# A change to a kernel

A Trainium2 kernel in raw Bass. Each change is traced through the code before it is run; then its result is given, and at the end why.

## The inputs

From the reference program:

~~~python
kernel_name = 'mk_gnn_preln_d4_gnn_r8_1a58f6'
~~~

The reference program's inputs, by name, type and shape:

~~~text
x: float32 [1250, 512]
src: int32 [40000]
dst: int32 [40000]
edge_attr_20: float32 [40000, 20]
edge_attr_4: float32 [40000, 4]
edge_type_32: int32 [40000]
edge_weight: float32 [40000]
edge_weight1: float32 [40000, 1]
L0_gnn_bases: float32 [8, 512, 512]
L0_gnn_w_comp: float32 [32, 8]
L0_gnn_h_bias: float32 [512]
L1_gnn_W1: float32 [512, 512]
L1_gnn_b1: float32 [512]
L1_gnn_W2: float32 [512, 512]
L1_gnn_b2: float32 [512]
L2_gnn_w_in2f_s: float32 [128, 32]
L2_gnn_w_in2f_v: float32 [128, 32]
L2_gnn_W1: float32 [20, 32]
L2_gnn_b1: float32 [32]
L2_gnn_W2: float32 [32, 192]
L2_gnn_b2: float32 [192]
L2_gnn_w_f2o1_s: float32 [64, 128]
L2_gnn_w_f2o1_v: float32 [64, 128]
L2_gnn_w_f2o2_s: float32 [128, 128]
L2_gnn_w_f2o2_v: float32 [128, 128]
L3_gnn_label: int32 [1]
L3_gnn_W1_l: float32 [512, 512]
L3_gnn_W1_r: float32 [512, 512]
L3_gnn_b1: float32 [512]
L3_gnn_W2_l: float32 [512, 512]
L3_gnn_W2_r: float32 [512, 512]
L3_gnn_b2: float32 [512]
~~~

## The kernel

This version passes the check below. Parts that the changes do not touch are left out, as marked.

~~~python
import concourse.bass as bass
from concourse import mybir
from contextlib import ExitStack
P = 128
NODES, FEAT, EDGES = 1250, 512, 40000
BLOCKS = -(-NODES // P)
LAST = NODES - (BLOCKS - 1) * P
HALF = BLOCKS // 2
KIN = FEAT // P
CHUNKS = 320
REAL_CHUNKS = -(-EDGES // P)
TAIL = EDGES - (REAL_CHUNKS - 1) * P
# ... lines 13 to 15 left out
DSTP = WINDOWS * WIN + 4
# ... lines 17 to 22 left out
QUAD = 4
# ... lines 24 to 34 left out
MSG = 256
# ... lines 36 to 39 left out
NEAR = 31
# ... lines 41 to 53 stand in the diff
assert EDGES // P + BLOCKS <= PLACES
assert (EDGES - (SELF * BLOCKS - 1) * P) // P + BLOCKS <= STEPS * (QUAD - 1) and SELF * BLOCKS <= STEPS
def rows(n):
    return P if n < BLOCKS - 1 else LAST
# ... lines 58 to 60 left out
    def up(self):
        self.n = self.n + 1
        return 1
def graph_layers(nc, src, dst, dst_next, etype, norm, attr, x, bases, w_comp, h_bias, g_w1, g_b1, g_w2, g_b2,
# ... lines 65 to 68 left out
    i32, u16 = mybir.dt.int32, mybir.dt.uint16
    ALU, ACT = mybir.AluOpType, mybir.ActivationFunctionType
    h_rows = nc.dram_tensor("h_rows", (NODES, FEAT), f32).ap()
    x1_rows = nc.dram_tensor("x1_rows", (HALF * P, FEAT), f32).ap()
# ... lines 73 to 75 left out
    with ctx:
        def sb(scope, name, shape, dt):
            return scope.enter_context(nc.sbuf_tensor(name, shape, dt))
        def sem(name):
            return ctx.enter_context(nc.semaphore(name))
        ident = sb(ctx, "ident", [P, P], f32)
        ones = sb(ctx, "ones", [P, P], f32)
# ... lines 83 to 86 left out
        dst_i = sb(ctx, "dst_i", [P, CHUNKS], i32)
# ... lines 88 to 106 left out
        sized_i = sb(ctx, "sized_i", [P, 2], i32)
# ... lines 108 to 116 left out
        part = ExitStack()
# ... lines 118 to 134 left out
        wc_part = sb(part, "wc_part", [P, 3, QUAD * BASES], bf16)
        rel_id = sb(part, "rel_id", [P, 1], f32)
# ... lines 137 to 143 stand in the diff
        win_f, col_id = gath[0:1, 4, 0:CHUNKS], gath[:, 3, 0:P]
        near_hot = gath[:, 0, :].bitcast(bf16)[:, 0:BLOCKS * NEAR_CHUNKS].rearrange("p (s t) -> p s t", s=BLOCKS)
        next_i, rising = gath[:, 2, 0:CHUNKS].bitcast(i32), gath[:, 1, 0:CHUNKS]
        coef_scope.close()
        part = ExitStack()
        cnt = sb(part, "cnt", [P, BLOCKS, DSTP], u16)
# ... lines 150 to 152 left out
        base_t = sb(part, "base_t", [P, KIN, FEAT], f32)
        att = sb(part, "att", [P, 2, QUAD, ROW], f32)
# ... lines 155 to 171 stand in the diff
        shared.close()
        adj = sb(late, "adj", [P, BLOCKS, NODES], f32r)
        xs = sb(late, "xs", [P, BLOCKS, FEAT], f32)
# ... lines 175 to 186 left out
        py = sb(late, "py", [P, 2, QUAD, 2 * HID], f32)
# ... lines 188 to 230 left out
        w1_t = [xt[:, 0, :], xt[:, 1, :], z[:, 3, 4, 0:FEAT], z[:, 3, 5, 0:FEAT]]
        ps_all = ctx.enter_context(nc.psum_tensor("ps", [P, 8, 512], f32))
        ps = [ps_all[:, i, :] for i in range(8)]
# ... lines 234 to 236 left out
        ld_tab, ld_wc, ld_bias, st_h, st_zero, ld_w12, st_u, ld_mp, ld_mq, ld_x1 = semaphores(
            "ld_tab ld_wc ld_bias st_h st_zero ld_w12 st_u ld_mp ld_mq ld_x1")
# ... lines 239 to 242 left out
        ld_xl, ld_xz, ld_xh, st_x = semaphores("ld_xl ld_xz ld_xh st_x")
# ... lines 244 to 248 left out
        const, zero_ok, cnt_in, hit_ok, g_o, ga_o, z_zero, z_zero_a, et_hot, win_out, win_pe, cnt_pe, coef_pe, coef_ok, fit_ok = semaphores(
            "const zero_ok cnt_in hit_ok g_o ga_o z_zero z_zero_a et_hot win_out win_pe cnt_pe coef_pe coef_ok fit_ok")
        src_ok, hot_abs, hot_src = semaphores("src_ok hot_abs hot_src")
        ln_stat, ln_std, ln_rs, ln_h = semaphores("ln_stat ln_std ln_rs ln_h")
        idx_ok, spread_ok, z_pe, z_add = semaphores("idx_ok spread_ok z_pe z_add")
        g_idx, g_gath, g_spread, g_pe, g_add, edges_done = semaphores(
            "g_idx g_gath g_spread g_pe g_add edges_done")
        in_ok, rank_pe, rank_ok, cnt_zero = semaphores("in_ok rank_pe rank_ok cnt_zero")
        hot_ok, a_pe, a_add, ga_hot, ga_pe, ga_add, cnt_done = semaphores(
            "hot_ok a_pe a_add ga_hot ga_pe ga_add cnt_done")
        tile_pe, half_pe, o_free, o_done, att_ok = semaphores(
            "tile_pe half_pe o_free o_done att_ok")
        adj_act, adj_ok, deg_pe, deg_ok, deg_sq, dis_ok, bias_ok, low_ok = semaphores(
            "adj_act adj_ok deg_pe deg_ok deg_sq dis_ok bias_ok low_ok")
# ... lines 263 to 267 left out
        dve_o, act_o = semaphores("dve_o act_o")
        at_free, near_pe, near_ev, node_pe, node_ok = semaphores("at_free near_pe near_ev node_pe node_ok")
        ld_w1, ld_mu, ld_w3, ld_w4, ld_w5, ld_next, split_ok = semaphores("ld_w1 ld_mu ld_w3 ld_w4 ld_w5 ld_next split_ok")
# ... lines 271 to 275 left out
        OCT = 2 * QUAD
        OCTS = REAL_CHUNKS // OCT
        LAST_ORDER = [HALF - 1, 0, 1, 2, 3]
        RANK_QUAD, SLOT_QUAD, SLOT_STEPS = 2, 2 + 2 * BLOCKS, 13
# ... lines 280 to 288 stand in the diff
            return [n for n in range(BLOCKS) if JOINS[n] <= s < JOINS[n] + TILES]
        ORDERED = [(s, n) for s in range(UPPER - KIN) for n in users(s)]
        EARLY_N = len([s for s, n in ORDERED if s < EARLY])
        COUNTED = len(ORDERED) - EARLY_N - COUNT_FROM
# ... lines 293 to 304 stand in the diff
            for i in range(skip, first):
# ... lines 306 to 313 left out
        def message_steps(eng, body, first=-QUAD):
# ... lines 315 to 417 left out
        def _(act):
# ... lines 419 to 422 left out
            def std_of(k, i, n):
                r = rows(n)
                act.wait_ge(ln_stat, BLOCKS * k + i + 1)
                nc.scalar.activation(std[0:r, n:n + 1], mv[0:r, n, 1:2], ACT.Sqrt, bias=epsb[0:r, :]).then_inc(ln_std, 1)
# ... lines 427 to 429 left out
            def evacuate_transposed(q, n):
                r = rows(n)
                act.wait_ge(tr_pe, q + 1)
                nc.scalar.activation(ht[:, :, n * P:n * P + r],
                                     ps[TURN[q % 2]][:, :].rearrange("p (k c) -> p k c", k=KIN)[:, :, 0:r], ACT.Copy)\
                    .then_inc(ht_ok, 1)
# ... lines 436 to 469 left out
            nc.scalar.activation(zero_t, epsb[:, :].to_broadcast([P, ZROW]), ACT.Copy, scale=0.0).then_inc(zero_ok, 1)
            def base_tile(t):
                k, b = tile_of(t) % KIN, tile_of(t) // KIN
                if t >= KIN:
# ... lines 474 to 485 stand in the diff
                for c in range(2):
# ... lines 487 to 490 left out
                nc.scalar.activation(hot_s[:, p % PAIRS, :, :], hot_s[:, p % PAIRS, :, :], ACT.Relu, bias=1.0, scale=-1.0)\
# ... lines 492 to 503 stand in the diff
            act.wait_ge(src_ok, 1)
# ... lines 505 to 524 stand in the diff
                    source_pair(pairs)
# ... lines 526 to 552 stand in the diff
                        act.wait_ge(dis_ok, 1)
# ... lines 554 to 672 left out
        def _(pool):
# ... lines 674 to 712 left out
            def rest_of_program(skip):
                pool.wait_ge(rank_ok, 1)
# ... lines 715 to 726 stand in the diff
                            pool.wait_ge(ld_att[par], loaded)
                        if c == OCT and chunks == 2 * OCT:
                            copy_slots((i + 1) * 2 * OCT, 1 - turn_of)
                        nc.gpsimd.indirect_dma_start(
                            out=slots, out_offset=bass.IndirectOffsetOnAxis(
                                ap=idx_s[0:r, turn_of, c:c + 1], axis=0),
# ... lines 733 to 739 stand in the diff
                scatter_lap(laps, 1, REAL_CHUNKS - laps * 2 * OCT)
                pool.wait_ge(adj_ok, BLOCKS)
# ... lines 742 to 798 left out
        def _(pe):
# ... lines 800 to 814 left out
            for i in range(2 * SLICES):
# ... lines 816 to 822 stand in the diff
# ... lines 823 to 844 left out
            def rank(k):
                if k == 0:
                    mm(ps[7][:, 0:1], ones[0:1, :], fit_f[:, :], start=True, stop=True)
                pe.wait_ge(in_ok, k + 1)
                mm(ps[5][:, 0:CHUNKS], below[:, :], in_blk, start=True, stop=True)
# ... lines 850 to 870 stand in the diff
                elif t == JOINS[n] + TILES - 1:
                    last.then_inc(half_pe, 1)
            with pe.If(fit == 1):
# ... lines 874 to 880 left out
# ... lines 881 to 886 stand in the diff
                        pe.wait_ge(g_spread, c * WINDOWS + k + 1)
                        add_edges(ps[0], 0, spread[:, 0, 0, :, :]).then_inc(g_pe, 1)
            def layers(upper, lower, graph, near):
                def transpose_rows(q, n, vectors=False):
                    r = rows(n)
                    pe.wait_ge(h_row, q + 1)
                    after(pe, ht_ok, ht_of(q) - 1)
                    bank, h = ps[TURN[q % 2]], hr[0:r, q % RING_H, :]
                    for k in range(KIN):
                        part = h[:, k - 1 + P:FEAT:3] if vectors and k else h[:, k * P:(k + 1) * P]
                        last = nc.tensor.transpose(bank[:, k * P:k * P + r], part, ident[0:r, 0:r])
                    last.then_inc(tr_pe, 1)
                def product(p, turned, n, w, ht=ht):
                    r = rows(n)
                    pe.wait_ge(ht_ok, turned)
                    after(pe, split_ok, p - 1)
                    for k in range(KIN):
                        last = mm(ps[6 + p % 2][0:r, :], ht[:, k, n * P:n * P + r], w[k], start=(k == 0), stop=(k == KIN - 1))
                    last.then_inc(lin_pe, 1)
                def aggregate(lap, n, bank, order=range(BLOCKS)):
                    r = rows(n)
                    for i, s in enumerate(order):
# ... lines 909 to 915 stand in the diff
                    last.then_inc(agg_pe, 1)
                def aggregate_turned(lap, i, bank, order=range(BLOCKS)):
                    k, (a, b) = i % KIN, GROUPS[i // KIN]
                    for j, s in enumerate(order):
# ... lines 920 to 926 stand in the diff
# ... lines 927 to 937 left out
                for i in range(BLOCKS + 1):
# ... lines 939 to 951 stand in the diff
# ... lines 952 to 1138 left out
            with pe.If(fit == 1):
                base_products(True, counts_behind)
# ... lines 1141 to 1148 stand in the diff
                    with pe.Fori(0, WINDOWS) as k:
                        pe.wait_ge(ga_hot, c * WINDOWS + k + 1)
                        mm(ps[5][:, 0:AWIN], hot_d[:, 1, 0:P], hot_d[:, 0, 0:AWIN], start=True, stop=True).then_inc(ga_pe, 1)
# ... lines 1152 to 1154 left out
        def _(dve):
            v = nc.vector
            n_v = Count()
            def layernorm(k, src_t, ready, between=None, order=range(BLOCKS)):
                at_stat, at_std = {}, {}
                def stats(i):
                    if i < BLOCKS:
                        n = order[i]
                        ready(n)
                        v.bn_stats(stat6[0:rows(n), n, :], src_t[0:rows(n), n, :]).then_inc(dve_o, n_v.up())
                        at_stat[i] = n_v.n
                    if 1 <= i < BLOCKS + 1:
                        n, r = order[i - 1], rows(order[i - 1])
                        dve.wait_ge(dve_o, at_stat[i - 1])
                        v.bn_aggr(mv[0:r, n, :], stat6[0:r, n, :]).then_inc(ln_stat, 1)
                for i in range(BLOCKS + 3):
                    stats(i)
                    if between:
                        between(i)
                    if 2 <= i < BLOCKS + 2:
                        n, r = order[i - 2], rows(order[i - 2])
                        dve.wait_ge(ln_std, BLOCKS * k + i - 1)
                        v.reciprocal(rstd[0:r, n:n + 1], std[0:r, n:n + 1]).then_inc(dve_o, n_v.up())
                        at_std[i - 2] = n_v.n
                    if 3 <= i < BLOCKS + 3:
                        n, r = order[i - 3], rows(order[i - 3])
                        dve.wait_ge(dve_o, at_std[i - 3])
                        v.scalar_tensor_tensor(nmr[0:r, n:n + 1], mv[0:r, n, 0:1], -1.0, rstd[0:r, n:n + 1],
                                               ALU.mult, ALU.mult).then_inc(ln_rs, 1)
# ... lines 1184 to 1210 left out
            v.tensor_tensor(rising, next_i, dst_i[:, :], ALU.is_ge).then_inc(dve_o, n_v.up())
# ... lines 1212 to 1221 stand in the diff
            v.scalar_tensor_tensor(tmp_a, tmp_a, float(BLOCKS), tmp_i, ALU.mult, ALU.add)\
                .then_inc(dve_o, n_v.up())
            dve.wait_ge(dve_o, n_v.n)
            v.tensor_scalar(acol[:, :], tmp_a, -1.0, float(AWIN), ALU.max, ALU.min).then_inc(cnt_in, 1)
            dve.wait_ge(cnt_pe, 1)
# ... lines 1227 to 1237 left out
            def coefficients(i):
# ... lines 1239 to 1245 left out
                if j and half:
                    c = slice((j - 1) * ETS * QUAD, j * ETS * QUAD)
                    dve.wait_ge(coef_pe, 2 * j)
                    v.tensor_tensor(coef[:, c, :],
                                    ps[(j - 1) % 3][:, 0:ETS * QUAD * BASES].rearrange("p (t b) -> p t b", b=BASES),
                                    norm_f[:, c].unsqueeze(2).broadcast_to([P, ETS * QUAD, BASES]), ALU.mult)\
# ... lines 1252 to 1260 stand in the diff
                    coefficients(i - 3)
# ... lines 1262 to 1271 stand in the diff
            dve.wait_ge(dve_o, n_v.n)
# ... lines 1273 to 1304 left out
            def add_quad(g, par, further, chunks=QUAD, beside_chunk=None):
                w = load4(win_i[0:1, bass.ds(g * QUAD, QUAD)], DSTP - WIN)
                for q in range(chunks):
# ... lines 1308 to 1311 left out
                    if q == 0 and further:
# ... lines 1313 to 1319 stand in the diff
                    v.tensor_scalar(blk_i, src_i[:, :], 7, None, ALU.logical_shift_right).then_inc(dve_o, n_v.up())
                if i == 1:
                    dve.wait_ge(dve_o, n_v.n)
                    v.tensor_copy(blk_f, blk_i).then_inc(dve_o, n_v.up())
# ... lines 1324 to 1330 stand in the diff
                    dve.wait_ge(dve_o, n_v.n)
# ... lines 1332 to 1346 stand in the diff
                    dve.wait_ge(dve_o, n_v.n)
                    v.tensor_scalar(sized_i[:, 1:2], sized_i[:, 0:1], 7, None, ALU.logical_shift_right)\
                        .then_inc(dve_o, n_v.up())
                    v.tensor_tensor(place, place, in_blk, ALU.mult).then_inc(dve_o, n_v.up())
# ... lines 1351 to 1359 left out
            def slot_step(i):
# ... lines 1361 to 1385 left out
                if i == 10:
                    v.tensor_scalar(nth, blk_i, P - 1, 4, ALU.bitwise_and, ALU.logical_shift_left).then_inc(dve_o, n_v.up())
                    v.tensor_scalar(third, chunk, 4, 11, ALU.logical_shift_right, ALU.logical_shift_left).then_inc(dve_o, n_v.up())
                if i == 11:
                    v.tensor_scalar(blk_i, chunk, QUAD * QUAD - 1, None, ALU.bitwise_and).then_inc(dve_o, n_v.up())
# ... lines 1391 to 1396 stand in the diff
                if 0 <= k < BLOCKS:
# ... lines 1398 to 1400 left out
            def all_ranks():
                for i in range(3):
                    rank_begin(i)
# ... lines 1404 to 1410 stand in the diff
                make_hit(par, par)
# ... lines 1412 to 1416 left out
            with dve.If(fit == 1):
                v.memset(turn[:, 0:1], 0.0).then_inc(z_add, 1)
                for par in range(2):
# ... lines 1420 to 1425 stand in the diff
                add_quad(FULL_QUADS - 2, 0, True)
                add_quad(FULL_QUADS - 1, 1, False)
                add_quad(FULL_QUADS, 0, False, REST)
# ... lines 1429 to 1434 stand in the diff
                    with dve.Fori(0, WINDOWS) as k:
# ... lines 1436 to 1438 left out
                        v.tensor_scalar(one_off[:, 0:1], one_off[:, 0:1], -float(WIN), None, ALU.add).then_inc(g_o, 1)
                        v.tensor_tensor(spread[:, 0, 0, :, :],
                                        hit[:, 0, 0, :].unsqueeze(1).broadcast_to([P, BASES, WIN]),
                                        coef[:, bass.ds(c, 1), :].rearrange("p t b -> p (t b)").unsqueeze(2)
                                        .broadcast_to([P, BASES, WIN]), ALU.mult).then_inc(g_spread, 1)
# ... lines 1444 to 1446 left out
                        v.tensor_tensor(zw, zw, ps[0][:, 0:KIN * SPREAD].rearrange("p (k b d) -> p k b d", k=KIN, b=BASES), ALU.add)\
# ... lines 1448 to 1455 stand in the diff
                    .then_inc(hot_ok, 1)
            def count_oct(g, further=OCT, chunks=OCT):
                w = load4(win_i[0:1, bass.ds(g * OCT, OCT)], DSTP - WIN)
                for q in range(chunks):
# ... lines 1460 to 1468 left out
                    if apart == 0 and 0 <= low < 3 * HALF:
# ... lines 1470 to 1487 stand in the diff
                dve.wait_ge(cnt_done, 1)
                v.tensor_tensor(cnt_sum[:, 0:2, :], cnt_sum[:, 0:2, :], cnt_sum[:, 2:4, :], ALU.add).then_inc(cnt_done, 1)
                dve.wait_ge(cnt_done, 2)
                v.tensor_tensor(cnt_sum[:, 0, :], cnt_sum[:, 0, :], cnt_sum[:, 1, :], ALU.add).then_inc(cnt_done, 1)
# ... lines 1492 to 1496 left out
            def layers(graph, near):
                n_v.n = shared_waits
                def lower_part(p, n, scale=None):
                    r = rows(n)
                    bank, up = ps[6 + p % 2][0:r, :], hs[0:r, n, :].bitcast(f32)
                    dve.wait_ge(hi_ok, p + 1)
                    if scale is None:
                        v.tensor_tensor(hl[0:r, n, :], bank, up, ALU.subtract).then_inc(split_ok, 1)
                    else:
                        v.scalar_tensor_tensor(hl[0:r, n, :], bank, scale, up, ALU.mult, ALU.subtract).then_inc(split_ok, 1)
                def scaled(n):
                    return dis[0:rows(n), n:n + 1]
# ... lines 1509 to 1511 left out
                def degrees():
                    dve.wait_ge(deg_pe, 1)
                    v.tensor_copy(deg[:, 0:BLOCKS - 1], ps[7][:, 0:BLOCKS - 1])
                    v.tensor_copy(deg[0:LAST, BLOCKS - 1:BLOCKS], ps[7][0:LAST, BLOCKS - 1:BLOCKS]).then_inc(deg_ok, 1)
                    dve.wait_ge(deg_ok, 1)
                    v.tensor_scalar(inv[:, :], deg[:, :], 1.0, None, ALU.max).then_inc(dve_o, n_v.up())
                    dve.wait_ge(dve_o, n_v.n)
# ... lines 1519 to 1531 stand in the diff
                    if i == 7:
                        dve.wait_ge(deg_sq, 1)
# ... lines 1534 to 1543 stand in the diff
                        v.tensor_copy(graph[:, above, :], cnt[:, above, 0:NODES]).then_inc(dve_o, n_v.up())
# ... lines 1545 to 1555 stand in the diff
                        r = rows(n)
# ... lines 1557 to 1792 left out
def kernel(x, src, dst, edge_attr_20, edge_attr_4, edge_type_32, edge_weight, edge_weight1, L0_gnn_bases, L0_gnn_w_comp,
# ... lines 1794 to 1799 left out
# ... lines 1800 to 1806 stand in the diff
    words = [np.asarray(edge_attr_20), np.asarray(edge_attr_4), np.asarray(edge_weight).reshape(EDGES, 1),
# ... lines 1808 to 1832 left out
~~~

## The check

Each version is built for the chip and then run in the instruction-level simulator with its race detector on. The run must end, and the outputs must be finite and agree with the reference within bounds. A version can fail by a data race, a semaphore race, a deadlock, NaN or inf, wrong values, a read of memory that it has not written, or a refusal by the build. The simulator fills memory that was never written with NaN and refuses most reads of bytes that still belong to an earlier tile. The race detector takes semaphore waits and drains, with what follows from them, as order. Queue order serves between TensorE's matmuls and transposes, except in the row-tile case below; on another engine it does not order a compute instruction's write after an earlier compute instruction's read, whatever the distance. It also counts as data races, when nothing orders them, two engines on one PSUM bank and 32-partition quadrant, reads included; two matmuls from different row tiles of one tiling mode into one bank and quadrant; and two Pool instructions in which different Q7 cores both read or both write the same 16 partitions, the cores being counted from each operand's start partition. A wait on an engine's compute instruction covers its earlier compute instructions. Most reads of SBUF or PSUM bytes last written under another tensor's name are refused, padding included.

## Change 1, to the kernel above

~~~diff
--- before.py
+++ after.py
@@ -41,13 +41,15 @@
 RING_H = 4
 GROUPS = [(0, 3 * P), (3 * P, 6 * P), (6 * P, NODES)]
 TURNED = KIN * len(GROUPS)
-UPPER_FIRST = [9, 5, 6, 7, 8, 0, 1, 2, 3, 4]
-ADJ_ORDER = [9, 0, 5, 1, 6, 2, 7, 3, 8, 4]
+LOWER_FIRST = [4, 0, 1, 2, 3, 5, 6, 7, 8, 9]
+ADJ_ORDER = [4, 5, 0, 6, 1, 7, 2, 8, 3, 9]
 ETS = 8
 SLICES = CHUNKS // QUAD // ETS
 NEAR_CHUNKS, SELF = 94, 8
-DONE_BY = [106, 148, 180, 207, 231]
-JOINS = [0, 20, 26, 52, 52, 84, 84, 84, 84, 84]
+FRONT = 96
+DONE_BY = [35, 55, 73, 90, FRONT]
+SORT_AT, SORT_END = 256, 576
+JOINS = [0, 20, 26, 58, 52, 90, 90, 90, 90, 90]
 BANKS = [4, 5, 6, 3, 4, 0, 1, 2, 3, 4]
 PACK = 1 << 16
 OFFSET = 1 << 24
@@ -137,7 +139,7 @@
         pid = sb(part, "pid", [P, 1], f32)
         pid_i = sb(part, "pid_i", [P, 2], i32)
         inside = sb(part, "inside", [P, 1], f32)
-        near_n = sb(part, "near_n", [P, BLOCKS + 1 + HALF], f32)
+        near_n = sb(part, "near_n", [P, BLOCKS + 2 + HALF], f32)
         near_b = sb(part, "near_b", [1, BLOCKS + 2 + HALF], f32)
         part.close()
         tmp_a, tmp_b, tmp_i = gath[:, 7, 0:CHUNKS], gath[:, 6, 0:CHUNKS], gath[:, 5, 0:CHUNKS].bitcast(i32)
@@ -155,17 +157,19 @@
         part.close()
         z_scope.close()
         cnt_f = cnt[:, :, :].rearrange("p s d -> p (s d)").bitcast(f32)
-        sort_t = base_t[:, :, :].rearrange("p k f -> p (k f)")
         zero_t = att[:, 0, :, :].rearrange("p c w -> p (c w)")
         src_neg = src_i[:, :].bitcast(f32)
-        run_sum, place, blk_f, slot_f, blk_i, in_blk = (sort_t[:, CHUNKS * i:CHUNKS * (i + 1)] for i in range(6))
-        blk_i, in_blk = blk_i.bitcast(i32), in_blk[:, 0:CHUNKS // 2].bitcast(bf16)
-        x_low = [z[:, 2, 0:KIN, m * P:(m + 1) * P] for m in range(HALF)]
-        x_add = [z[:, 1, 0:KIN, m * P:(m + 1) * P] for m in range(HALF)]
-        bias0 = z[:, 2, 5, 0:FEAT]
+        run_sum, place, blk_f, slot_f, blk_i, sixth = (z[:, KIN - 1, b, SORT_AT:SORT_END] for b in range(6))
+        blk_i, in_blk = blk_i.bitcast(i32), sixth[:, 0:CHUNKS // 2].bitcast(bf16)
+        MID = HALF * P
+        def of_upper(k):
+            own = [z[:, k, 0:KIN, MID + m * P:MID + (m + 1) * P] for m in range(HALF - 1)]
+            return own + [z[:, k, KIN:2 * KIN, MID:MID + P]]
+        x_low, x_add = of_upper(2), of_upper(1)
+        bias0 = z[:, 3, 6, MID:MID + FEAT]
         deg_part = [z[:, 3, 0, 0:HALF * P], z[:, 3, 1, 0:NODES - HALF * P]]
         cnt_sum = z[:, 1, 4:7, :].rearrange("p b d -> p (b d)").bitcast(u16)[:, 0:HALF * NODES].rearrange("p (s d) -> p s d", s=HALF)
-        x_high = [z[:, 0, j, 0:FEAT] for j in range(5)]
+        x_high = [z[:, 0, j, MID:MID + FEAT] for j in range(HALF)]
         late = ExitStack()
         shared = ExitStack()
         adj_any = sb(shared, "adj_any", [P, BLOCKS, NODES], f32)
@@ -280,9 +284,11 @@
         CLEARED = BLOCKS * DSTP // 4
         TILES = BASES * KIN
         EARLY, LOWER, UPPER = JOINS[3], JOINS[HALF], JOINS[HALF] + TILES
-        BASE_CHUNK, PER_CHUNK = 4 * (SLOT_QUAD + 4) + 4, (21, 50)
+        RANKED = 4 * (SLOT_QUAD + 4)
+        BEGIN, ALONE = DONE_BY[0] + 5, JOINS[1]
         COUNT_FROM = 8
-        assert JOINS[1] + TILES == EARLY and LOWER == EARLY + TILES and REAL_CHUNKS == OCTS * OCT + 1
+        assert JOINS[2] + TILES == EARLY and LOWER == EARLY + TILES and REAL_CHUNKS == OCTS * OCT + 1
+        assert FRONT % (2 * OCT) == 0 and SORT_END - SORT_AT == CHUNKS and RANKED < FRONT + NEAR_CHUNKS
         def tile_of(s):
             return s % TILES if s < LOWER else s - LOWER
         def users(s):
@@ -293,12 +299,16 @@
         def counted(i):
             return max(0, min(REAL_CHUNKS, (i + 1 - COUNT_FROM) * REAL_CHUNKS // COUNTED))
         def due(c):
-            return max(0, min(EARLY_N, (c + 1 - BASE_CHUNK) * PER_CHUNK[0] // PER_CHUNK[1]))
+            if c < RANKED:
+                return max(0, (c + 1 - BEGIN) * ALONE // (RANKED + 1 - BEGIN))
+            return min(EARLY_N, ALONE + (c + 1 - RANKED) * (EARLY_N - ALONE) // (REAL_CHUNKS - OCT - RANKED))
         def tile_end(s):
             return len([1 for t, n in ORDERED if t <= s]) - EARLY_N - 1
         LOW_OCT, LOW_APART = counted(tile_end(LOWER + 6)) // OCT + 1, 5
         assert LOW_OCT * OCT + 3 * HALF * LOW_APART < REAL_CHUNKS - 2 * OCT
-        assert all(due(DONE_BY[n]) <= ORDERED.index((JOINS[n], n)) for n in range(HALF - 2))
+        def complete(n):
+            return DONE_BY[n] if n == 0 else max(DONE_BY[n], RANKED)
+        assert all(due(complete(n)) <= ORDERED.index((JOINS[n], n)) for n in (0, 1, 2, 4))
         REAL_QUADS = -(-REAL_CHUNKS // QUAD)
         ATT_DONE = [16 * len([t for t in range(REAL_CHUNKS) if t // QUAD % 2 == par]) for par in range(2)]
         def steps(eng, n, first, last, body, skip=0):
@@ -474,12 +484,13 @@
                     act.wait_ge(tile_pe, t - KIN + 1)
                 act.dma_start(base_t[:, k, :], bases[b, k * P:(k + 1) * P, :]).then_inc(ld_base[k], 16)
             def take_block(m):
-                if m < HALF - 1:
+                r, a = rows(HALF + m), (HALF + m) * P
+                if m < HALF - 2:
                     act.wait_ge(half_pe, m + 1)
                 else:
-                    act.wait_ge(tile_pe, LOWER)
-                nc.scalar.activation(x_low[m], ps[BANKS[m]].rearrange("p (a n) -> p a n", a=KIN), ACT.Copy).then_inc(o_free, 1)
-                act.dma_start(x_add[m], x[m * P:(m + 1) * P, :].rearrange("p (a n) -> p a n", a=KIN)).then_inc(ld_xl, 16)
+                    act.wait_ge(tile_pe, JOINS[m] + TILES)
+                nc.scalar.activation(x_low[m][0:r], ps[BANKS[m]][0:r, :].rearrange("p (a n) -> p a n", a=KIN), ACT.Copy).then_inc(o_free, 1)
+                act.dma_start(x_add[m][0:r], x[a:a + r, :].rearrange("p (a n) -> p a n", a=KIN)).then_inc(ld_xl, 16)
             def source_pair(p):
                 if p >= PAIRS:
                     act.wait_ge(a_pe, 2 * (p - PAIRS) + 2)
@@ -492,12 +503,11 @@
                     .then_inc(hot_src, 1)
             act.wait_ge(coef_ok, SLICES)
             act.wait_ge(fit_ok, 1)
-            act.wait_ge(rank_ok, 1)
             for t in range(EARLY + KIN):
                 base_tile(t)
-                if t == JOINS[0] + TILES - 1 + KIN:
-                    take_block(0)
-            take_block(1)
+                for m in range(HALF - 2):
+                    if t == JOINS[m] + TILES - 1 + KIN:
+                        take_block(m)
             act.wait_ge(edges_done, 1)
             nc.scalar.activation(cnt_f[:, 0:CLEARED], epsb[:, :].to_broadcast([P, CLEARED]), ACT.Copy, scale=0.0)\
                 .then_inc(cnt_zero, 1)
@@ -505,20 +515,20 @@
             pairs = 0
             for t in range(EARLY + KIN, UPPER):
                 base_tile(t)
-                if t == JOINS[2] + TILES - 1 + KIN:
-                    take_block(2)
+                if t == EARLY + KIN:
                     for k in range(2):
                         act.dma_start(w1_t[k], g_w1[k * P:(k + 1) * P, :]).then_inc(ld_w1, 16)
                 if t == LOWER - 1 + KIN:
+                    take_block(4)
                     take_block(3)
-                    take_block(4)
                     act.dma_start(bias0, h_bias.to_broadcast([P, FEAT])).then_inc(ld_bias, 16)
                 if LOWER + KIN <= t < LOWER + KIN + 2:
-                    for m in (HALF + 2 * (t - LOWER - KIN), HALF + 2 * (t - LOWER - KIN) + 1):
-                        act.dma_start(x_high[m - HALF], x[m * P:m * P + P, :]).then_inc(ld_xh, 16)
+                    for m in (2 * (t - LOWER - KIN), 2 * (t - LOWER - KIN) + 1):
+                        act.dma_start(x_high[m], x[m * P:(m + 1) * P, :]).then_inc(ld_xh, 16)
                 if t == LOWER + KIN + 2:
-                    m = BLOCKS - 1
-                    act.dma_start(x_high[m - HALF][0:LAST, :], x[m * P:m * P + LAST, :]).then_inc(ld_xh, 16)
+                    m = HALF - 1
+                    act.dma_start(x_high[m], x[m * P:(m + 1) * P, :]).then_inc(ld_xh, 16)
+                if t == UPPER - KIN:
                     for k in range(2, KIN):
                         act.dma_start(w1_t[k], g_w1[k * P:(k + 1) * P, :]).then_inc(ld_w1, 16)
                 while pairs <= REAL_CHUNKS // 2 and 2 * (pairs - PAIRS) + 2 <= counted(tile_end(t - KIN + 1) - 1):
@@ -526,27 +536,31 @@
                     pairs += 1
             assert pairs == REAL_CHUNKS // 2 + 1
             for m in range(HALF):
+                r = rows(HALF + m)
                 act.wait_ge(o_done, m + 1)
-                act.dma_start(x1_rows[m * P:(m + 1) * P, :].rearrange("p (a n) -> p a n", a=KIN), x_low[m]).then_inc(st_x, 16)
+                act.dma_start(x1_rows[m * P:m * P + r, :].rearrange("p (a n) -> p a n", a=KIN), x_low[m][0:r]).then_inc(st_x, 16)
             act.wait_ge(st_x, 16 * HALF)
             act.wait_ge(tile_pe, UPPER - KIN)
-            act.dma_start(xs[:, 0:HALF, :], x1_rows.rearrange("(n p) f -> p n f", p=P)).then_inc(ld_x1, 16)
+            act.wait_ge(cnt_done, 4)
+            full = (HALF - 1) * P
+            act.dma_start(xs[:, HALF:BLOCKS - 1, :], x1_rows[0:full, :].rearrange("(n p) f -> p n f", p=P)).then_inc(ld_x1, 16)
+            act.dma_start(xs[0:LAST, BLOCKS - 1, :], x1_rows[full:full + LAST, :]).then_inc(ld_x1, 16)
             for i in range(BLOCKS + 4):
                 if i < BLOCKS:
-                    std_of(1, i, UPPER_FIRST[i])
+                    std_of(1, i, LOWER_FIRST[i])
                 if 1 <= i < BLOCKS + 1:
-                    n = UPPER_FIRST[i - 1]
+                    n = LOWER_FIRST[i - 1]
                     normed_rows(1, i - 1, n, xs, row_slot(i - 1, n)).then_inc(h_row, 1)
                 if 2 <= i < BLOCKS + 2:
-                    evacuate_transposed(i - 2, UPPER_FIRST[i - 2])
+                    evacuate_transposed(i - 2, LOWER_FIRST[i - 2])
                 if 5 <= i < BLOCKS:
                     act.wait_ge(o_done, BLOCKS)
-                    s = UPPER_FIRST[i - HALF]
+                    s = LOWER_FIRST[i - HALF]
                     nc.scalar.activation(adj[:, s, :], cnt[:, s, 0:NODES], ACT.Copy).then_inc(adj_act, 1)
                 if i == BLOCKS + 2:
                     spread_by_node(0, (0, 1, 2))
                 if i >= 4:
-                    n = UPPER_FIRST[i - 4]
+                    n = LOWER_FIRST[i - 4]
                     if i == 4:
                         act.wait_ge(deg_ok, 1)
                         nc.scalar.activation(dis[:, :], deg[:, :], ACT.Sqrt, bias=1.0).then_inc(deg_sq, 1)
@@ -715,12 +729,12 @@
                 pool.wait_ge(st_zero, 16 * FILLS)
                 def copy_slots(chunk, turn_of):
                     nc.gpsimd.tensor_copy(idx_s[:, turn_of, :], slot_i[:, bass.ds(chunk, QUAD * QUAD)]).then_inc(att_ok, 1)
-                def scatter_lap(i, turn_of, chunks=2 * OCT):
+                def scatter_lap(i, turn_of, chunks=2 * OCT, ends=False):
                     copied = in_reg(pool, i + 1)
                     pool.wait_ge(st_zero, 16 * FILLS)
                     pool.wait_ge(att_ok, copied)
                     for c in range(chunks):
-                        par, r = c // QUAD % 2, P if chunks == 2 * OCT or c < chunks - 1 else TAIL
+                        par, r = c // QUAD % 2, TAIL if ends and c == chunks - 1 else P
                         if c % QUAD == 0:
                             loaded = in_reg(pool, i * 32 + c // OCT * 16 + 16)
                             pool.wait_ge(rank_ok, 1)
@@ -733,7 +747,13 @@
                             in_=att[0:r, par, c % QUAD, :], in_offset=None).then_inc(st_att[par], 16)
                 laps = REAL_CHUNKS // (2 * OCT)
                 copy_slots(0, 0)
-                with pool.Fori(0, laps // 2) as i:
+                front = FRONT // (2 * OCT)
+                with pool.Fori(0, front // 2 - 1) as i:
+                    for turn_of in range(2):
+                        scatter_lap(i * 2 + turn_of, turn_of)
+                scatter_lap(front - 2, 0)
+                scatter_lap(front - 1, 1, ends=True)
+                with pool.Fori(front // 2, laps // 2) as i:
                     for turn_of in range(2):
                         scatter_lap(i * 2 + turn_of, turn_of)
                 scatter_lap(laps - 1, 0)
@@ -816,7 +836,7 @@
                 j, half = i // 2, i % 2
                 if i == BLOCKS:
                     pe.wait_ge(cnt_in, 3)
-                    mm(ps[6][0:1, 1:BLOCKS + 2 + HALF], ones[:, 0:1], near_n[:, :], start=True, stop=True).then_inc(cnt_pe, 1)
+                    mm(ps[6][0:1, 1:BLOCKS + 2 + HALF], ones[:, 0:1], near_n[:, 0:BLOCKS + 1 + HALF], start=True, stop=True).then_inc(cnt_pe, 1)
                 pe.wait_ge(et_hot, i + 1)
                 if i >= 6:
                     pe.wait_ge(coef_ok, j - 2)
@@ -850,21 +870,26 @@
                 mm(ps[6][:, 0:CHUNKS], ones_b[:, :], in_blk, start=True, stop=True).then_inc(rank_pe, 1)
             def product_of(t, n):
                 k, b = tile_of(t) % KIN, tile_of(t) // KIN
-                return mm(ps[BANKS[n]][0:rows(n), :], z[:, k, b, n * P:n * P + rows(n)], base_t[:, k, :],
+                of = (n + HALF) % BLOCKS
+                return mm(ps[BANKS[n]][0:rows(of), :], z[:, k, b, of * P:of * P + rows(of)], base_t[:, k, :],
                           start=(t == JOINS[n]), stop=(t == JOINS[n] + TILES - 1))
             def base_product(i, in_order):
                 t, n = ORDERED[i]
                 if n == users(t)[0]:
                     pe.wait_ge(ld_base[t % KIN], 16 * (t // KIN + 1))
                 if t == JOINS[n]:
-                    if in_order and n < HALF - 2:
-                        pe.wait_ge(z_add, DONE_BY[n] + 1)
+                    if in_order and n in (0, 1, 2, 4):
+                        pe.wait_ge(z_add, complete(n) + 1)
                     elif in_order and n == 3:
                         pe.wait_ge(z_add, REAL_CHUNKS)
                     elif not in_order or n >= HALF:
                         pe.wait_ge(edges_done, 1)
-                    if n >= HALF - 1:
-                        pe.wait_ge(o_free, 1 if n == HALF - 1 else n - HALF + 1)
+                    if n == HALF - 1:
+                        pe.wait_ge(o_free, 1)
+                    if BANKS[n] == BANKS[HALF - 1] and n > HALF:
+                        pe.wait_ge(o_free, HALF - 1)
+                    if BANKS[n] == BANKS[HALF - 2] and n > HALF:
+                        pe.wait_ge(o_free, HALF)
                 last = product_of(t, n)
                 if n == users(t)[-1]:
                     last.then_inc(tile_pe, 1)
@@ -881,6 +906,8 @@
                 for i in range(due(REAL_CHUNKS - 1), EARLY_N):
                     base_product(i, True)
             with pe.Else():
+                for k in range(BLOCKS):
+                    rank(k)
                 with pe.Fori(0, REAL_CHUNKS) as c:
                     with pe.Fori(0, WINDOWS) as k:
                         pe.wait_ge(g_gath, c * 16 + 16)
@@ -909,7 +936,7 @@
                         if n == 0:
                             if lap == 0:
                                 pe.wait_ge(adj_ok, i + 1)
-                            pe.wait_ge(split_ok, lap * BLOCKS + (UPPER_FIRST.index(s) if lap == 0 else i) + 1)
+                            pe.wait_ge(split_ok, lap * BLOCKS + (LOWER_FIRST.index(s) if lap == 0 else i) + 1)
                         for part in (upper, lower):
                             last = mm(bank[0:r, :], graph[0:rows(s), s, n * P:n * P + r], part[0:rows(s), s, :],
                                       start=(i == 0 and part is upper), stop=(i == BLOCKS - 1 and part is lower))
@@ -920,7 +947,7 @@
                         if i == 0:
                             if lap == 0:
                                 pe.wait_ge(adj_ok, j + 1)
-                            pe.wait_ge(split_ok, lap * BLOCKS + (UPPER_FIRST.index(s) if lap == 0 else j) + 1)
+                            pe.wait_ge(split_ok, lap * BLOCKS + (LOWER_FIRST.index(s) if lap == 0 else j) + 1)
                         for part in (upper, lower):
                             last = mm(bank[:, 0:b - a], part[0:rows(s), s, k * P:(k + 1) * P], graph[0:rows(s), s, a:b],
                                       start=(j == 0 and part is upper), stop=(j == BLOCKS - 1 and part is lower))
@@ -939,13 +966,13 @@
                     if i < BLOCKS:
                         if i == 1:
                             pe.wait_ge(o_done, HALF + 1)
-                        transpose_rows(i, UPPER_FIRST[i])
+                        transpose_rows(i, LOWER_FIRST[i])
                     if i == 1:
                         pe.wait_ge(ld_w1, 16 * KIN)
                     if i == 2:
                         pe.wait_ge(deg_ok, 1)
                     if i:
-                        product(i - 1, i, UPPER_FIRST[i - 1], w1_t)
+                        product(i - 1, i, LOWER_FIRST[i - 1], w1_t)
                     if i == BLOCKS - 1:
                         pe.wait_ge(o_done, BLOCKS)
                         pe.wait_ge(dis_ok, 1)
@@ -1141,8 +1168,6 @@
                 layers(hs, hl, adj, True)
             with pe.Else():
                 pe.sem_inc(a_pe, REAL_CHUNKS)
-                for k in range(BLOCKS):
-                    rank(k)
                 for i in range(EARLY_N):
                     base_product(i, False)
                 with pe.Fori(0, REAL_CHUNKS) as c:
@@ -1212,10 +1237,12 @@
             dve.wait_ge(dve_o, n_v.n)
             v.tensor_tensor(tmp_b, tmp_b, rising, ALU.mult).then_inc(dve_o, n_v.up())
             dve.wait_ge(dve_o, n_v.n)
-            v.tensor_tensor(rising[:, 0:CHUNKS - NEAR], dst_i[:, NEAR:CHUNKS], dst_i[:, 0:CHUNKS - NEAR], ALU.is_gt)\
-                .then_inc(dve_o, n_v.up())
+            for a, n, further in ((0, FRONT - NEAR, NEAR), (FRONT, REAL_CHUNKS - NEAR - FRONT, FRONT + NEAR),
+                                  (REAL_CHUNKS - NEAR, NEAR, 0)):
+                last = v.tensor_tensor(rising[:, a:a + n], dst_i[:, further:further + n], dst_i[:, a:a + n], ALU.is_gt)
+            last.then_inc(dve_o, n_v.up())
             dve.wait_ge(dve_o, n_v.n)
-            v.tensor_tensor(tmp_b[:, 0:CHUNKS - NEAR], tmp_b[:, 0:CHUNKS - NEAR], rising[:, 0:CHUNKS - NEAR], ALU.mult)\
+            v.tensor_tensor(tmp_b[:, 0:REAL_CHUNKS], tmp_b[:, 0:REAL_CHUNKS], rising[:, 0:REAL_CHUNKS], ALU.mult)\
                 .then_inc(dve_o, n_v.up())
             dve.wait_ge(dve_o, n_v.n)
             v.tensor_reduce(inside[:, :], tmp_b, mybir.AxisListType.X, ALU.add).then_inc(cnt_in, 1)
@@ -1252,9 +1279,18 @@
                         .then_inc(coef_ok, 1)
             def beside(i):
                 if i == 1:
-                    for n in range(HALF):
+                    for n in range(HALF - 1):
                         v.tensor_scalar(near_n[:, BLOCKS + 1 + n:BLOCKS + 2 + n], dst_i[:, DONE_BY[n]:DONE_BY[n] + 1],
-                                        (n + 1) * P - 0.5, float(SELF), ALU.is_ge, ALU.mult)
+                                        (HALF + n + 1) * P - 0.5, float(SELF), ALU.is_ge, ALU.mult)
+                    ends = near_n[:, BLOCKS + HALF:BLOCKS + 1 + HALF]
+                    begins = near_n[:, BLOCKS + 1 + HALF:BLOCKS + 2 + HALF]
+                    v.tensor_scalar(ends, dst_i[:, REAL_CHUNKS - 1:REAL_CHUNKS], MID - 0.5, float(SELF), ALU.is_lt, ALU.mult)
+                    v.tensor_scalar(begins, dst_i[:, 0:1], SORT_END - 0.5, 1.0, ALU.is_ge, ALU.mult).then_inc(dve_o, n_v.up())
+                if i == 2:
+                    dve.wait_ge(dve_o, n_v.n)
+                    ends = near_n[:, BLOCKS + HALF:BLOCKS + 1 + HALF]
+                    begins = near_n[:, BLOCKS + 1 + HALF:BLOCKS + 2 + HALF]
+                    v.tensor_tensor(ends, ends, begins, ALU.mult)
                 if i == 2:
                     split_weights()
                 if i >= 3:
@@ -1262,10 +1298,10 @@
                 if i == 4:
                     split_rest()
             layernorm(0, x_in, lambda n: dve.wait_ge(ld_x[n // 2], 32), between=beside)
-            v.tensor_tensor(near_hot, tmp_i[:, 0:NEAR_CHUNKS].unsqueeze(1).broadcast_to([P, BLOCKS, NEAR_CHUNKS]),
+            v.tensor_tensor(near_hot, tmp_i[:, FRONT:FRONT + NEAR_CHUNKS].unsqueeze(1).broadcast_to([P, BLOCKS, NEAR_CHUNKS]),
                             iota_w[:, 0:BLOCKS].unsqueeze(2).broadcast_to([P, BLOCKS, NEAR_CHUNKS]), ALU.is_equal)\
                 .then_inc(dve_o, n_v.up())
-            v.tensor_scalar(near_n[:, BLOCKS:BLOCKS + 1], dst_i[:, NEAR_CHUNKS - 1:NEAR_CHUNKS], P - 0.5, float(SELF),
+            v.tensor_scalar(near_n[:, BLOCKS:BLOCKS + 1], dst_i[:, FRONT + NEAR_CHUNKS - 1:FRONT + NEAR_CHUNKS], P - 0.5, float(SELF),
                             ALU.is_lt, ALU.mult)
             dve.wait_ge(dve_o, n_v.n)
             v.tensor_reduce(near_n[:, 0:BLOCKS], near_hot, mybir.AxisListType.X, ALU.add).then_inc(dve_o, n_v.up())
@@ -1313,7 +1349,7 @@
                         make_hit(g + 2, par)
                     if beside_chunk:
                         beside_chunk(g * QUAD + q)
-            nth, chunk, third = run_sum.bitcast(i32), place.bitcast(i32), sort_t[:, 5 * CHUNKS:6 * CHUNKS].bitcast(i32)
+            nth, chunk, third = run_sum.bitcast(i32), place.bitcast(i32), sixth.bitcast(i32)
             def rank_begin(i):
                 if i == 0:
                     v.memset(start_k[:, 0:1], -float(OFFSET))
@@ -1324,7 +1360,7 @@
                 if i == 2:
                     dve.wait_ge(dve_o, n_v.n)
                     v.memset(blk_f[:, REAL_CHUNKS:CHUNKS], -1.0)
-                    v.memset(blk_f[TAIL:P, REAL_CHUNKS - 1:REAL_CHUNKS], -1.0)
+                    v.memset(blk_f[TAIL:P, FRONT - 1:FRONT], -1.0)
                     v.memset(slot_f, 0.0).then_inc(dve_o, n_v.up())
             def rank_step(k, i):
                 if i == 0:
@@ -1332,15 +1368,18 @@
                     v.tensor_scalar(in_blk, blk_f, float(k), None, ALU.is_equal).then_inc(in_ok, 1)
                 if i == 4:
                     dve.wait_ge(rank_pe, k + 1)
-                    v.tensor_tensor_scan(run_sum, ones[:, 0:1].to_broadcast([P, CHUNKS]), ps[6][:, 0:CHUNKS],
-                                         start_k[:, k:k + 1], ALU.mult, ALU.add).then_inc(dve_o, n_v.up())
+                    v.tensor_tensor_scan(run_sum[:, FRONT:CHUNKS], ones[:, 0:1].to_broadcast([P, CHUNKS - FRONT]),
+                                         ps[6][:, FRONT:CHUNKS], start_k[:, k:k + 1], ALU.mult, ALU.add).then_inc(dve_o, n_v.up())
+                    dve.wait_ge(dve_o, n_v.n)
+                    v.tensor_tensor_scan(run_sum[:, 0:FRONT], ones[:, 0:1].to_broadcast([P, FRONT]), ps[6][:, 0:FRONT],
+                                         run_sum[:, CHUNKS - 1:CHUNKS], ALU.mult, ALU.add).then_inc(dve_o, n_v.up())
                     if k == 0:
                         for j, (a, b) in enumerate(((-float(SELF), 0.0), (float(PACK // (QUAD - 1) + 1), 0.0),
                                                     (1.0 - SELF, OFFSET / PACK), (float(SELF), 0.0), (float(P), 0.0))):
                             v.tensor_scalar(fit_k[:, j:j + 1], ps[7][:, 0:1], a, b, ALU.mult, ALU.add)
                 if i == 5:
                     dve.wait_ge(dve_o, n_v.n)
-                    v.scalar_tensor_tensor(sized_i[:, 0:1], run_sum[:, CHUNKS - 1:CHUNKS], P - 1.0, start_k[:, k:k + 1],
+                    v.scalar_tensor_tensor(sized_i[:, 0:1], run_sum[:, FRONT - 1:FRONT], P - 1.0, start_k[:, k:k + 1],
                                            ALU.add, ALU.subtract).then_inc(dve_o, n_v.up())
                     v.tensor_tensor(place, run_sum, ps[5][:, 0:CHUNKS], ALU.add).then_inc(dve_o, n_v.up())
                 if i == 6:
@@ -1391,6 +1430,11 @@
                     v.tensor_tensor(nth, nth, third, ALU.bitwise_or).then_inc(dve_o, n_v.up())
                 if i == 12:
                     v.tensor_tensor(slot_i[:, :], nth, blk_i, ALU.bitwise_or).then_inc(rank_ok, 1)
+                if i == SLOT_STEPS:
+                    dve.wait_ge(rank_ok, 1)
+                if SLOT_STEPS <= i < SLOT_STEPS + 3:
+                    b = 2 * (i - SLOT_STEPS)
+                    v.memset(z[:, KIN - 1, b:b + 2, SORT_AT:SORT_END], 0.0).then_inc(dve_o, n_v.up())
             def ranks_beside(c):
                 rank_begin(c - QUAD)
                 k, i = divmod(c - QUAD * RANK_QUAD, 2 * QUAD)
@@ -1404,7 +1448,7 @@
                 for k in range(BLOCKS):
                     for i in range(2 * QUAD):
                         rank_step(k, i)
-                for i in range(SLOT_STEPS):
+                for i in range(SLOT_STEPS + 3):
                     slot_step(i)
             dve.wait_ge(coef_ok, SLICES)
             for par in range(2):
@@ -1420,6 +1464,7 @@
                     make_spread(par, par)
                 for g in range(SLOT_QUAD + 4):
                     add_quad(g, g % 2, True, beside_chunk=ranks_beside)
+                dve.wait_ge(dve_o, n_v.n)
                 with dve.Fori(SLOT_QUAD // 2 + 2, FULL_QUADS // 2 - 1) as i:
                     for par in range(2):
                         add_quad(i * 2 + par, par, True)
@@ -1429,6 +1474,9 @@
                 dve.wait_ge(z_add, REAL_CHUNKS + 1)
                 v.memset(one_off[:, 1:2], 0.0).then_inc(edges_done, 1)
             with dve.Else():
+                n_v.n = at_edges
+                all_ranks()
+                dve.wait_ge(dve_o, n_v.n)
                 v.memset(turn[:, 0:1], 0.0).then_inc(g_add, 1)
                 with dve.Fori(0, REAL_CHUNKS) as c:
                     v.tensor_scalar(one_off[:, 0:1], dst_i[:, bass.ds(c, 1)], 0.0, None, ALU.add).then_inc(g_o, 1)
@@ -1448,8 +1496,6 @@
                             .then_inc(g_add, 1)
                 dve.wait_ge(g_add, REAL_CHUNKS * WINDOWS + 1)
                 v.memset(one_off[:, 1:2], 0.0).then_inc(edges_done, 1)
-                n_v.n = at_edges
-                all_ranks()
             v.memset(cnt_f[:, CLEARED:], 0.0).then_inc(dve_o, n_v.up())
             def make_hot(t, slot):
                 v.tensor_scalar(hot_d[:, slot, 0:AWIN], iota_a[:, 0:AWIN], acol[:, bass.ds(t, 1)], None, ALU.is_equal)\
@@ -1470,18 +1516,19 @@
                         take_low(low // 3, low % 3)
             def take_low(m, step):
                 r = rows(HALF + m)
+                bias_low = bias0.rearrange("p (a n) -> p a n", a=KIN)[0:r]
                 if m == 0 and step == 0:
                     dve.wait_ge(o_free, HALF)
                     dve.wait_ge(ld_xl, 16 * HALF)
                     dve.wait_ge(ld_xh, 16 * HALF)
                     dve.wait_ge(ld_bias, 16)
                 if step == 0:
-                    v.tensor_tensor(x_low[m], x_low[m], x_add[m], ALU.add).then_inc(low_ok, 1)
+                    v.tensor_tensor(x_low[m][0:r], x_low[m][0:r], x_add[m][0:r], ALU.add).then_inc(low_ok, 1)
                 if step == 1:
-                    v.tensor_tensor(x_high[m][0:r, :], x_high[m][0:r, :], bias0[0:r, :], ALU.add).then_inc(bias_ok, 1)
+                    v.tensor_tensor(x_high[m], x_high[m], bias0, ALU.add).then_inc(bias_ok, 1)
                 if step == 2:
                     dve.wait_ge(low_ok, m + 1)
-                    v.tensor_tensor(x_low[m], x_low[m], bias0.rearrange("p (a n) -> p a n", a=KIN), ALU.add).then_inc(o_done, 1)
+                    v.tensor_tensor(x_low[m][0:r], x_low[m][0:r], bias_low, ALU.add).then_inc(o_done, 1)
             def sum_blocks():
                 dve.wait_ge(tile_pe, UPPER - KIN)
                 v.tensor_tensor(cnt_sum[:, :, :], cnt[:, 0:HALF, 0:NODES], cnt[:, HALF:BLOCKS, 0:NODES], ALU.add).then_inc(cnt_done, 1)
@@ -1519,13 +1566,12 @@
                     v.reciprocal(inv[:, :], inv[:, :])
                 def taken(n):
                     r = rows(n)
-                    if n >= HALF:
-                        dve.wait_ge(half_pe, HALF + UPPER_FIRST.index(n))
-                        v.tensor_tensor(xs[0:r, n, :], ps[n - HALF][0:r, :], x_high[n - HALF][0:r, :], ALU.add)\
-                            .then_inc(o_done, 1)
-                        dve.wait_ge(o_done, HALF + UPPER_FIRST.index(n) + 1)
+                    if n < HALF:
+                        dve.wait_ge(half_pe, HALF - 1 + LOWER_FIRST.index(n))
+                        v.tensor_tensor(xs[0:r, n, :], ps[n][0:r, :], x_high[n], ALU.add).then_inc(o_done, 1)
+                        dve.wait_ge(o_done, HALF + LOWER_FIRST.index(n) + 1)
                     else:
-                        dve.wait_ge(ld_x1, 16)
+                        dve.wait_ge(ld_x1, 32)
                 def early_lower(i):
                     if i == 3:
                         degrees()
@@ -1534,10 +1580,10 @@
                         v.reciprocal(dis[:, :], dis[:, :]).then_inc(dis_ok, 1)
                         dve.wait_ge(dis_ok, 1)
                     if i >= 8:
-                        lower_part(i - 8, UPPER_FIRST[i - 8], scaled(UPPER_FIRST[i - 8]))
-                layernorm(1, xs, taken, between=early_lower, order=UPPER_FIRST)
+                        lower_part(i - 8, LOWER_FIRST[i - 8], scaled(LOWER_FIRST[i - 8]))
+                layernorm(1, xs, taken, between=early_lower, order=LOWER_FIRST)
                 for s in range(HALF):
-                    above = UPPER_FIRST[s]
+                    above, lies = LOWER_FIRST[s], LOWER_FIRST[HALF + s]
                     r = rows(above)
                     dve.wait_ge(adj_act, s + 1)
                     if not near:
@@ -1545,11 +1591,12 @@
                         dve.wait_ge(dve_o, n_v.n)
                     diag = graph[0:r, above, above * P:above * P + r]
                     v.tensor_tensor(diag, diag.bitcast(f32), ident[0:r, 0:r], ALU.add).then_inc(adj_ok, 1)
-                    v.tensor_copy(graph[:, s, :], cnt[:, s, 0:NODES]).then_inc(dve_o, n_v.up())
-                    lower_part(HALF + s, UPPER_FIRST[HALF + s], scaled(UPPER_FIRST[HALF + s]))
-                    dve.wait_ge(dve_o, n_v.n)
-                    diag = graph[0:P, s, s * P:(s + 1) * P]
-                    v.tensor_tensor(diag, diag.bitcast(f32), ident[:, :], ALU.add).then_inc(adj_ok, 1)
+                    v.tensor_copy(graph[:, lies, :], cnt[:, lies, 0:NODES]).then_inc(dve_o, n_v.up())
+                    lower_part(HALF + s, lies, scaled(lies))
+                    dve.wait_ge(dve_o, n_v.n)
+                    r = rows(lies)
+                    diag = graph[0:r, lies, lies * P:lies * P + r]
+                    v.tensor_tensor(diag, diag.bitcast(f32), ident[0:r, 0:r], ALU.add).then_inc(adj_ok, 1)
                 def add_bias(read):
                     dve.wait_ge(h_row, read)
                     for n in range(BLOCKS):
@@ -1800,7 +1847,9 @@
     def by_chunks(a, fill=0):
         a = np.asarray(a).reshape(EDGES, -1)
         pad = np.full((CHUNKS * P - EDGES, a.shape[1]), fill, a.dtype)
-        return np.concatenate([a, pad]).reshape(CHUNKS, P, -1).transpose(1, 0, 2)
+        a = np.concatenate([a, pad]).reshape(CHUNKS, P, -1)
+        first = REAL_CHUNKS - FRONT
+        return np.concatenate([a[first:REAL_CHUNKS], a[:first], a[REAL_CHUNKS:]]).transpose(1, 0, 2)
     order = [0, 3, 1, 2]
     f32 = np.float32
     etype = by_chunks(edge_type_32)[:, :, 0].reshape(P, SLICES, ETS, QUAD).transpose(1, 3, 2, 0).reshape(SLICES * QUAD, ETS * P)
~~~

### Trace

1. The diff, hunk by hunk.
 - Constants: `LOWER_FIRST`, `ADJ_ORDER`, `FRONT = 96`, new `DONE_BY`, `SORT_AT/SORT_END`, and `JOINS = [0, 20, 26, 58, 52, 90, ...]`.
 - `near_n` gains a column.
 - Sort scratch moves from `base_t` to `z[:, 3, 0..5, 256:576]`. `x_low`, `x_add`, `bias0` and `x_high` move to z columns from `MID` = 640.
 - Asserts, `due` and `complete` change.
 - ACT: `take_block` takes rows of blocks 5..9, the wait on `rank_ok` before base tiles goes, the x loads are swapped, and there are two `ld_x1` loads.
 - Pool: scatter laps split at the front, with `ends`.
 - PE: `near_n` slice, `of = (n + HALF) % BLOCKS`, new `o_free` waits, and `rank` moved in the Else branch.
 - DVE: fit tests, the scan in two pieces, memsets of the scratch, `take_low`, `taken`, and the adjacency order.
 - Host: `by_chunks` rotates the chunks.

2. Numbers. REAL_CHUNKS = 313, TAIL = 64, LAST = 98, KIN = 4. The old assert `JOINS[1] + TILES == EARLY` gives 20 + TILES = 52, so TILES = 32 and BASES = 8. New values are EARLY = 58, LOWER = 90, UPPER = 122.

3. Do the asserts hold? 26+32 = 58, 58+32 = 90, 313 = 39*8+1, 96 % 16 = 0, 576-256 = 320, RANKED = 4*(22+4) = 104 < 190. EARLY_N = 32+32+32+6 = 102. `due(35)` = 0 against index 0. `due(104)` = 20 + 82//201 = 20, against index 21 for (20, 1) and 34 for (26, 2). COUNTED = 300-102-8 = 190. `tile_end(96)` = 92, counted = 85*313//190 = 140, LOW_OCT = 18, and 144+75 = 219 < 297. All hold.

4. Rotation. Positions 0..95 hold chunks 217..312, so the short chunk sits at 95. `v.memset(blk_f[TAIL:P, FRONT - 1:FRONT], -1.0)` and `scatter_lap(front - 1, 1, ends=True)` with c = 15 of lap 5 (5*16+15 = 95) agree. Pool laps are 0..3, 4, 5, 6..17, 18, 19, with none missed. The scan starts at position 96 for low nodes, then continues into 0..95 from `run_sum[:, CHUNKS - 1:CHUNKS]`, after a wait. The total is read at `FRONT - 1`. This closes.

5. Scratch in z. Slot steps 13..15 memset b = 0..5, `dve.wait_ge(rank_ok, 1)` precedes them, and `dve.wait_ge(dve_o, n_v.n)` stands before the Fori. Front chunks are tested as `dst_i[:, 0:1]` ≥ 575.5, above column 576. Chunks at 96..103 begin at the lowest nodes. Closed as far as printed; the initial zeroing of z is left out.

6. Overlap of `x_add[4]` = `z[:, 1, 4:8, 640:768]` with `cnt_sum` over `z[:, 1, 4:7, :]`. Could the DVE write precede the read of `x_add[4]`? That read increments `low_ok`, and step 2 has `dve.wait_ge(low_ok, m + 1)`, in program order before `sum_blocks` if all lows are taken first. The LOW_OCT assert keeps them ahead of the last octs. Closed.

7. PSUM banks. `BANKS` = 4,5,6,3,4 then 0,1,2,3,4. n = 4 joins bank 4 at s = 52 after `o_free` 1 (block 0 taken). Take order is 0,1,2,4,3. n = 9 waits 4 and n = 8 waits 5. At s = 83 users are [3, 4], so n = 4 ends with `tile_pe`; at 89 n = 3 also does. `half_pe` gets three increments before the lower group, matching `HALF - 1 + LOWER_FIRST.index(n)`. Closed.

8. Base tiles across LOWER. `tile_of` returns `s % TILES if s < LOWER else s - LOWER`. The loader takes `k, b = tile_of(t) % KIN, ...`, waits `act.wait_ge(tile_pe, t - KIN + 1)`, and writes `base_t[:, k, :]` with `ld_base[k]`. PE waits `pe.wait_ge(ld_base[t % KIN], 16 * (t // KIN + 1))` and reads `base_t[:, k, :]` with k = `tile_of(t) % KIN`. Does `t % KIN` still equal k?
 - t = 0: both 0.
 - t = 52: tile 20, both 0.
 - t = 58: tile 26, both 2.
 - t = 89: tile 25, both 1.
 - t = 90: tile 0, k = 0, but t % 4 = 2. Before the change LOWER was 84, a multiple of 4, so both agreed.

9. Consequence for the write. Load 90 goes to slot 0 after `tile_pe` ≥ 87, which means tiles 0..86 are done. Slot 0 is then held by tile 88 (88 % 32 = 24, k = 0). PE reads it at s = 88, and that read ends only with `tile_pe` = 89. Nothing in load 90's wait covers it. Load 91 likewise writes slot 1 after `tile_pe` ≥ 88 while tile 89 reads slot 1. Even load 88 itself, a DMA write to the same slot, need not have landed: only PE's wait for it at s = 88 would show that. The Trainium skill (DMA: Bandwidth & Descriptors) says that two DMAs through one engine are not ordered, and only the full semaphore count orders them.

10. Consequence for the read. At s = 90 PE waits `ld_base[2]` ≥ 16*23 = 368. Loads with k = 2 below 90 are t = 2..86, 22 of them, 352 in all; the 23rd is load 92. The product reads slot 0, filled by load 90, the 24th on `ld_base[0]`. PE's last wait there was 368, at s = 88. Load 92 comes from the same queue but its completion does not cover load 90, by the same rule. So the read of `base_t[:, 0]` at s = 90 is also unordered with the DMA.

11. Could it hang instead? s = 90 needs load 92, which waits `tile_pe` ≥ 89, already true. s = 91 needs `ld_base[3]` 368, from load 93, which waits 90, true. s = 92 needs `ld_base[0]` 384, load 90. s = 94 needs `ld_base[2]` 384, load 96, which waits 93. At the end, `ld_base[2]` counts 22 + 8 = 30, enough for the last wait on it. No deadlock.

12. Semaphore side. Load 90's increments on `ld_base[0]` are not ordered with PE's wait for 368 at s = 88, since `tile_pe` 87 precedes that wait. Load 88's and load 90's increments can both feed it. A semaphore race is thus possible in the same place, a near rival to the data race.

13. Forecast. Rotation, scan, banks and counts close. The fault is the shift of LOWER to 90, not a multiple of KIN, with slots chosen by `tile_of(t) % KIN` and waits by `t % KIN`. The overwrite of slot 0 against tile 88, then the uncovered read at tile 90, stand on every schedule as unordered accesses to `base_t`. The semaphore race at `ld_base[0]` ranks second, and wrong values after it. A data race is expected first.

Verdict before the run: it fails with a data race (chance of passing: 4 in 100).

### Result

The version failed with a data race.

~~~text
RaceCondition: Single-core race (core 0)
WRITE(base_t) without proper synchronization with prior op WRITE(base_t) that updates ld_base0 to 368, but this WRITE only waited on ld_base0 >= 352. Both are SDMA packets (numbered per (queue, engine) ring, over the whole run, in the order their producers registered them): prior is packets on HWDGE queue of Activation (qActDynamicHW) engines 0,1,2,3,4,5,6,7,8,9,10,11,12,13,14,15 (#93 on engine 0); current is packets on HWDGE queue of Activation (qActDynamicHW) engines 0,1,2,3,4,5,6,7,8,9,10,11,12,13,14,15 (#95 on engine 0): same ring (engine 0), but no packet from #93 up to (not including) #9 [cut]
Prior Instruction I-704 : ACT DMACopy wait:S[tile_pe]>=85 out=[dt.float32@base_t_set:[[2048, 128], [1, 512]]] in=[dt.float32@in_bases_dram_set+1572864:[[512, 128], [1, 512]]] queue=qActDynamicHW mode=Copy oob_is_err=True cce_op=AluOpType.bypass single_packet=False ant_dge_precooked=True  update:S[ld_base0]+=16
Current Instruction I-713 : ACT DMACopy wait:S[tile_pe]>=87 out=[dt.float32@base_t_set:[[2048, 128], [1, 512]]] in=[dt.float32@in_bases_dram_set:[[512, 128], [1, 512]]] queue=qActDynamicHW mode=Copy oob_is_err=True cce_op=AluOpType.bypass single_packet=False ant_dge_precooked=True  update:S[ld_base0]+=16
~~~

## Trying a fix

Step 9 found it. I-704, waiting for `tile_pe` 85, is load 88 and takes `ld_base0` to 368; I-713, waiting for 87, is load 90. Both write slot 0, and 87 covers only 352. Moving the joins keeps `LOWER` and `UPPER` multiples of `KIN`, and keeps the tile order.

~~~diff
--- before.py
+++ after.py
@@ -50,5 +50,5 @@
 DONE_BY = [35, 55, 73, 90, FRONT]
 SORT_AT, SORT_END = 256, 576
-JOINS = [0, 20, 26, 58, 52, 90, 90, 90, 90, 90]
+JOINS = [0, 20, 28, 60, 52, 92, 92, 92, 92, 92]
 BANKS = [4, 5, 6, 3, 4, 0, 1, 2, 3, 4]
 PACK = 1 << 16
~~~

Load 92 now uses slot 0 after `tile_pe` 89, so tile 88 is finished, and PE waits on `ld_base[0]`. `EARLY` is 60, `UPPER` 124, `EARLY_N` 104, `COUNTED` 188 and `LOW_OCT` 18; the printed asserts hold and block 4 still ends with `tile_pe`. The risk is a second fault in the moved scratch or x tiles, or a left-out line tied to the old joins, that the first race hid. Chance of passing: 72 in 100.

The patched version passed the check.

The pass confirms that the one-line patch cures the fault: with `LOWER` at 92, the loads on both sides of the restart are again four apart on a slot. No wait is added and no part of the change is given up; the third and fourth entries of `JOINS` and its last five come two steps later. The printed lines show no other place to mend. The patched version was not run on a chip.

## Why change 1 failed

A slot of `base_t` may be refilled only after the load that filled it has landed and its tile has been read. The wait `t - KIN + 1` gives this only when loads of one slot are at least KIN apart; before the change `LOWER` = 84 kept them so. A chip is exposed too: load 90 is issued after `tile_pe` 87, which does not cover tile 88's read of slot 0, so tile 88 could read tile 0's data.

The trace in hindsight. The verdict was right. Steps 8 and 9 decided it: the restart at `LOWER` = 90 breaks the spacing, and step 9 names the reported pair. Recounted, 352, 368, 384 and the 102, 190, 140, 219 of step 3 agree.

Step 10 is false where it says that load 92's completion does not cover load 90 and that the read at s = 90 is unordered; step 13 repeats the latter. The wait at s = 90 is for the full count of load 92. The Trainium skill (DMA: Bandwidth & Descriptors) says that each engine's increment lands only after every earlier write from that engine. These loads have one shape, one queue and all 16 engines, so load 90 has landed by then. The read of slot 0 at s = 90 is ordered after load 90; the overwrite of step 9 is the fault.

Steps 5 and 7 rest partly on left-out lines: the zeroing of z, and the last KIN tiles' `half_pe` increments. Step 12's semaphore race on `ld_base[0]` has the same cause, and the patched version lacks it, since `LOWER` = 92 restores the four-load spacing. That version keeps the rotation, split scan, scratch in z and bank scheme, so its pass clears the doubts about them, in the simulator only.

To carry over. When a schedule constant moves the point where a tile index restarts, check that it stays a multiple of the buffer ring's depth, if the slot is taken from the restarted index and the semaphore and reuse wait from the running one.
